# Rescheduling of the second half of the metaformer kernel: PSUM ring order, per-engine program order, one copy moved between engines, and finer counts for the root spread

A Trainium2 kernel in raw Bass, reviewed for correctness before it was run.

## The reference

~~~python
import numpy as np
import jax
import jax.numpy as jnp
def _softmax(x, axis=-1):
    return jax.nn.softmax(x, axis=axis)
def _gelu(x):
    return jax.nn.gelu(x, approximate=True)
def _silu(x):
    return jax.nn.silu(x)
def _sigmoid(x):
    return jax.nn.sigmoid(x)
def _layernorm(x, axis=-1, eps=1e-05):
    m = jnp.mean(x, axis=axis, keepdims=True)
    v = jnp.var(x, axis=axis, keepdims=True)
    return (x - m) / jnp.sqrt(v + eps)
def _scatter_add(tgt, idx, src, axis=0):
    return tgt.at[idx].add(src)
def _segment_sum(src, seg, n):
    return jax.ops.segment_sum(src, seg, n)
kernel_name = 'mk_metaformer_d1_conv_nhwc128_r4_08b6ea'
def setup_inputs(seed: int=0):
    np.random.seed(seed)
    _w = jnp.asarray
    def _rec_inputs():
        import jax
        import jax.numpy as jnp
        _gk = jax.random.key(seed)
        x = -0.000125 + 0.9999 * jax.random.normal(jax.random.fold_in(_gk, 1), (1, 128, 128, 32), jnp.float32)
        return x
    x = _rec_inputs()
    def _L0_conv_setup():
        import jax, jax.numpy as jnp
        import numpy as np
        D_PAIR = 32
        C = 32
        LN_EPS = 1e-05
        def _layernorm(x, w, b):
            m = jnp.mean(x, axis=-1, keepdims=True)
            v = jnp.var(x, axis=-1, keepdims=True)
            return (x - m) * jax.lax.rsqrt(v + LN_EPS) * w + b
        key = jax.random.key(seed)
        ks = jax.random.split(key, 12)
        B, N = (1, 128)
        Z_raw = jax.random.normal(ks[0], (B, N, N, D_PAIR), dtype=jnp.float32)
        Z_mask_row = jnp.ones((B, N, N), dtype=jnp.float32)
        s = 1.0 / np.sqrt(D_PAIR)
        return {'Z_raw': Z_raw, 'Z_mask_row': Z_mask_row, 'ln1_w': jnp.ones((D_PAIR,), jnp.float32), 'ln1_b': jnp.zeros((D_PAIR,), jnp.float32), 'lrp_w': jax.random.normal(ks[1], (2 * C, D_PAIR), jnp.float32) * s, 'lrp_b': jnp.zeros((2 * C,), jnp.float32), 'gate_w': jax.random.normal(ks[2], (2 * C, D_PAIR), jnp.float32) * (0.02 * s), 'gate_b': jnp.ones((2 * C,), jnp.float32), 'og_w': jax.random.normal(ks[3], (D_PAIR, D_PAIR), jnp.float32) * (0.02 * s), 'og_b': jnp.ones((D_PAIR,), jnp.float32), 'ln2_w': jnp.ones((C,), jnp.float32), 'ln2_b': jnp.zeros((C,), jnp.float32), 'op_w': jax.random.normal(ks[4], (D_PAIR, D_PAIR), jnp.float32) * (0.02 * s), 'out_bias': jnp.zeros((D_PAIR,), jnp.float32)}
    _L0_conv_all = _L0_conv_setup()
    _L0_conv_in = {k: v for k, v in _L0_conv_all.items() if k in ('Z_mask_row', 'ln1_w', 'ln1_b', 'lrp_w', 'lrp_b', 'gate_w', 'gate_b', 'og_w', 'og_b', 'ln2_w', 'ln2_b', 'op_w', 'out_bias')}
    del _L0_conv_all
    def _L0_ffn_setup():
        import jax, jax.numpy as jnp
        import numpy as np
        B, N, D, C, E, K = (8, 2048, 32, 32, 8, 2)
        key = jax.random.key(seed)
        k0, k1, k2 = jax.random.split(key, 3)
        x = jax.random.normal(k0, (B, N, D), dtype=jnp.float32)
        router_w = jax.random.normal(k1, (D, E), dtype=jnp.float32) * 0.05
        router_b = jnp.zeros((E,), dtype=jnp.float32)
        expert_w = jax.random.normal(k2, (E, D, C), dtype=jnp.float32) * (1.0 / np.sqrt(D))
        expert_b = jnp.zeros((E, C), dtype=jnp.float32)
        return {'x': x, 'router_w': router_w, 'router_b': router_b, 'expert_w': expert_w, 'expert_b': expert_b}
    _L0_ffn_all = _L0_ffn_setup()
    _L0_ffn_in = {k: v for k, v in _L0_ffn_all.items() if k in ('router_w', 'router_b', 'expert_w', 'expert_b')}
    del _L0_ffn_all
    return {'x': x, 'L0_conv_Z_mask_row': _L0_conv_in['Z_mask_row'], 'L0_conv_ln1_w': _L0_conv_in['ln1_w'], 'L0_conv_ln1_b': _L0_conv_in['ln1_b'], 'L0_conv_lrp_w': _L0_conv_in['lrp_w'], 'L0_conv_lrp_b': _L0_conv_in['lrp_b'], 'L0_conv_gate_w': _L0_conv_in['gate_w'], 'L0_conv_gate_b': _L0_conv_in['gate_b'], 'L0_conv_og_w': _L0_conv_in['og_w'], 'L0_conv_og_b': _L0_conv_in['og_b'], 'L0_conv_ln2_w': _L0_conv_in['ln2_w'], 'L0_conv_ln2_b': _L0_conv_in['ln2_b'], 'L0_conv_op_w': _L0_conv_in['op_w'], 'L0_conv_out_bias': _L0_conv_in['out_bias'], 'L0_ffn_router_w': _L0_ffn_in['router_w'], 'L0_ffn_router_b': _L0_ffn_in['router_b'], 'L0_ffn_expert_w': _L0_ffn_in['expert_w'], 'L0_ffn_expert_b': _L0_ffn_in['expert_b']}
def reference(x, L0_conv_Z_mask_row, L0_conv_ln1_w, L0_conv_ln1_b, L0_conv_lrp_w, L0_conv_lrp_b, L0_conv_gate_w, L0_conv_gate_b, L0_conv_og_w, L0_conv_og_b, L0_conv_ln2_w, L0_conv_ln2_b, L0_conv_op_w, L0_conv_out_bias, L0_ffn_router_w, L0_ffn_router_b, L0_ffn_expert_w, L0_ffn_expert_b):
    import jax
    import jax.numpy as jnp
    def _L0_conv_ref(Z_raw, Z_mask_row, ln1_w, ln1_b, lrp_w, lrp_b, gate_w, gate_b, og_w, og_b, ln2_w, ln2_b, op_w, out_bias):
        import jax, jax.numpy as jnp
        import numpy as np
        D_PAIR = 32
        C = 32
        LN_EPS = 1e-05
        def _layernorm(x, w, b):
            m = jnp.mean(x, axis=-1, keepdims=True)
            v = jnp.var(x, axis=-1, keepdims=True)
            return (x - m) * jax.lax.rsqrt(v + LN_EPS) * w + b
        z = _layernorm(Z_raw, ln1_w, ln1_b)
        g = jax.nn.sigmoid(z @ gate_w.T + gate_b)
        proj = (z @ lrp_w.T + lrp_b) * Z_mask_row[..., None] * g
        left, right = jnp.split(proj, 2, axis=-1)
        tri = jnp.einsum('bikc,bjkc->bijc', left, right)
        go = jax.nn.sigmoid(tri @ og_w.T + og_b)
        z2 = _layernorm(tri, ln2_w, ln2_b) @ op_w.T
        return tri + go * (z2 + out_bias)
    def _L0_ffn_ref(x, router_w, router_b, expert_w, expert_b):
        import jax, jax.numpy as jnp
        import numpy as np
        B, N, D, C, E, K = (8, 2048, 32, 32, 8, 2)
        router_probs = jax.nn.softmax(x @ router_w + router_b, axis=-1)
        top_p, top_i = jax.lax.top_k(router_probs, K)
        top_p = top_p / jnp.sum(top_p, axis=-1, keepdims=True)
        expert_out = jnp.einsum('bnd,edc->bnec', x, expert_w) + expert_b
        gathered = jnp.take_along_axis(expert_out, top_i[..., None], axis=2)
        return jnp.einsum('bnk,bnkc->bnc', top_p, gathered)
    def _gn(v, G=32, eps=1e-05):
        B_, H_, W_, C_ = v.shape
        g = v.reshape(B_, H_, W_, G, C_ // G)
        m = jnp.mean(g, axis=(1, 2, 4), keepdims=True)
        s = jnp.var(g, axis=(1, 2, 4), keepdims=True)
        return ((g - m) / jnp.sqrt(s + eps)).reshape(v.shape)
    def _ln_c(v, eps=1e-06):
        m = jnp.mean(v, axis=-1, keepdims=True)
        s = jnp.var(v, axis=-1, keepdims=True)
        return (v - m) / jnp.sqrt(s + eps)
    def _ln_t(v, eps=1e-05):
        m = jnp.mean(v, axis=-1, keepdims=True)
        s = jnp.var(v, axis=-1, keepdims=True)
        return (v - m) / jnp.sqrt(s + eps)
    def _to_tokens(v):
        B_, H_, W_, C_ = v.shape
        return v.reshape(B_, H_ * W_, C_)
    def _from_tokens(t, like):
        return t.reshape(like.shape)
    x = x + _L0_conv_ref(_ln_c(x), L0_conv_Z_mask_row, L0_conv_ln1_w, L0_conv_ln1_b, L0_conv_lrp_w, L0_conv_lrp_b, L0_conv_gate_w, L0_conv_gate_b, L0_conv_og_w, L0_conv_og_b, L0_conv_ln2_w, L0_conv_ln2_b, L0_conv_op_w, L0_conv_out_bias)
    t = _to_tokens(x)
    t = t + _L0_ffn_ref(_ln_t(t), L0_ffn_router_w, L0_ffn_router_b, L0_ffn_expert_w, L0_ffn_expert_b)
    x = _from_tokens(t, x)
    return x
_drawn_inputs = setup_inputs
def setup_inputs(seed=0):
    import zlib
    import numpy as np
    out = dict(_drawn_inputs(seed))
    spreads = {'L0_conv_Z_mask_row': (1.0, 0.2),
     'L0_conv_ln1_w': (1.0, 0.2),
     'L0_conv_ln1_b': (0.0, 0.1),
     'L0_conv_lrp_b': (0.0, 0.1),
     'L0_conv_gate_b': (1.0, 0.2),
     'L0_conv_og_b': (1.0, 0.6),
     'L0_conv_ln2_w': (1.0, 0.6),
     'L0_conv_ln2_b': (0.0, 2.0),
     'L0_conv_out_bias': (0.0, 0.592),
     'L0_ffn_router_b': (0.0, 0.1),
     'L0_ffn_expert_b': (0.0, 0.8)}
    factors = {'L0_conv_gate_w': 5.398, 'L0_conv_og_w': 22.866, 'L0_conv_op_w': 8.0}
    for name, (base, spread) in spreads.items():
        noise = np.random.default_rng([zlib.crc32(name.encode()), seed]).standard_normal(out[name].shape)
        drawn = base * np.exp(spread * noise) if base else spread * noise
        out[name] = jnp.asarray(drawn.astype(out[name].dtype))
    for name, factor in factors.items():
        out[name] = (out[name] * factor).astype(out[name].dtype)
    return out
~~~

## The kernel before

This version passed the check below.

Parts that the change does not touch are left out, as marked.

~~~python
from contextlib import ExitStack
import concourse.bass as bass
from concourse import mybir
P = 128
N = 128
C = 32
E = 8
R = P // C
F1 = 4 * C
G = 8
JG = N // G
W = JG * C
CH = JG // R
PARTS = 3
HG = G // 2
WARM = 9
STAY_WARM = 12
LN_C_EPS = 1e-6
LN_EPS = 1e-5
ALU = mybir.AluOpType
ACT = mybir.ActivationFunctionType
F32 = mybir.dt.float32
BF16 = mybir.dt.bfloat16
I32 = mybir.dt.int32
AX_X = mybir.AxisListType.X
HEAD = [("centre", P), ("z_scale", 1), ("z_bias", 1)]
NORM = [("ident", P), ("slot_mean", C), ("slot_first", P)]
EARLY = [("w1", F1), ("b1", F1), ("ln1_w", 1), ("ln1_b", 1), ("against_first", P), ("first", P)]
LATE = [("mask", N), ("w4", R * 2 * C), ("router", R * E), ("expert", 2 * C), ("expert_b", 2 * C),
        ("ln2_w", 1), ("ln2_b", 1), ("og_b", 1), ("out_b", 1), ("sel", 2 * R * P), ("slot", P),
        ("slot_bias", HG * C)]
CHOICE = [("pairs", P), ("versus", P), ("from_second", 1), ("beats", C), ("parts", PARTS * P)]
# ... lines 33 to 38 left out
def bass_metaformer(nc, x_F, head, norm, early, late, choice, out):
# ... lines 40 to 44 left out
    with ExitStack() as ctx:
        def sb(name, width, dt=F32):
            return ctx.enter_context(nc.sbuf_tensor(name, [P, width], dt))
        def sem(name):
            return ctx.enter_context(nc.semaphore(name))
        def grid(ap, inner=C):
            return ap.rearrange("p (j c) -> p j c", c=inner)
        ps = ctx.enter_context(nc.psum_tensor("ps", [P, 8, 512], F32))
# ... lines 53 to 94 left out
        def ecp(name):
            a, w = ecol[name]
            return early_sb[:, a:a + w]
        def lcp(name):
            a, w = lcol[name]
            return late_sb[:, a:a + w]
# ... lines 101 to 199 left out
        block = ctx.enter_context(nc.Block())
        def prod(slot, n):
            return (prod1, work)[slot][:, n * W:(n + 1) * W]
        POOL_N = [0, 2, 5]
        VECTOR_N = [n for n in range(2 * R) if n not in POOL_N]
# ... lines 205 to 213 left out
            return parts[h][:, part * W:(part + 1) * W]
        def col(tile, g):
            return tile[:, g * W:(g + 1) * W]
        def square_home(g):
            return col(gates, g % 4)
        def x1_square_home(g):
            homes = (rootT[0][:, :], logitF[1][:, :], w1[:, :], rootF[0][:, :])
            return col(ring, g) if g < HG else homes[g % HG]
        def by_chunk(tile, inner):
            return tile.rearrange("p (q g x) -> p g q x", q=CH, g=HG, x=C)[:, :, :, 0:inner]
        def by_group(tile, inner):
            return tile.rearrange("p (g q x) -> p g q x", g=HG, q=CH, x=inner)
        RING = [("t", 0), ("t", 1), ("g", 0), ("t", 2), ("t", 3), ("g", 1), ("g", 2), ("g", 3), ("root", 0), ("g", 4),
                ("g", 5), ("z", 0), ("z", 1), ("z", 2), ("z", 3), ("var", 0), ("logit", 0), ("root", 1),
                ("p", 0), ("p", 1), ("p", 2), ("p", 3), ("std", 0), ("wins", 0), ("back", 0), ("lead", 0), ("g", 6),
                ("g", 7), ("z", 4), ("z", 5), ("z", 6), ("z", 7), ("w", 0), ("var", 1), ("logit", 1), ("w", 1),
                ("w", 2), ("w", 3), ("std", 1), ("p", 4), ("p", 5), ("p", 6), ("p", 7), ("wins", 1), ("back", 1),
                ("lead", 1), ("y", 0), ("y", 1), ("w", 4), ("w", 5), ("y", 2), ("y", 3), ("w", 6), ("w", 7), ("y", 4),
                ("y", 5), ("y", 6), ("y", 7)]
        HELD = 4
        BY_VECTOR = [1, 3, 6, 7]
        CLOSED_BY_VECTOR = [1, 3, 7]
        X1_COPIED_BY_VECTOR = [1, 3, 5]
        def ring_bank(job):
            return ps[:, RING.index(job) % 4, :]
        def turn_bank(g):
            return ring_bank(("t", g)) if g < HG else ps[:, HELD + g % HG, :]
        def ring_wait(eng, job):
            k = RING.index(job)
            if k < 4:
                return
            kind, n = RING[k - 4]
            if kind == "t":
                if n in BY_VECTOR:
                    eng.wait_ge(s_f4v, BY_VECTOR.index(n) + 1)
                else:
                    eng.wait_ge(s_f4, copied_by_scalar(n))
                return
            if kind == "z":
                x1_copied(eng, n)
                return
            done = {"g": s_gs, "root": s_rf, "var": s_sf, "std": s_r5, "logit": s_lf,
                    "p": s_cmp, "wins": s_rm, "back": s_r2f, "lead": s_gap, "w": s_wf, "y": s_yf}[kind]
            eng.wait_ge(done, n + 1)
        def x1_copied(eng, *groups):
            by_vector = [sum(n <= g for n in X1_COPIED_BY_VECTOR) for g in groups if g in X1_COPIED_BY_VECTOR]
            by_scalar = [sum(n <= g and n not in X1_COPIED_BY_VECTOR for n in range(G))
                         for g in groups if g not in X1_COPIED_BY_VECTOR]
            if by_vector:
                eng.wait_ge(s_zfv, max(by_vector))
# ... lines 264 to 275 left out
        HN = N // 2
# ... lines 277 to 291 left out
        MASKED_BY_VECTOR = [3, 7, 11, 15]
        VAR_BANK, ROOT_BANK, W1_BANK = 4, 6, 5
        STD_BANK = [5, 7]
# ... lines 295 to 328 left out
        def _(pool):
# ... lines 330 to 339 left out
            pool.wait_ge(s_late, 16)
            pool.tensor_scalar(w4in[:, :], lcp("w4")[:, P:2 * P], lcp("ln2_w"), None, ALU.mult).then_inc(s_p2, 1)
            def masked(u):
                if u in MASKED_BY_VECTOR:
# ... lines 344 to 356 left out
            def residual(g):
                triF_ready(pool, g)
                pool.wait_ge(s_x[g], 16)
                pool.tensor_tensor(col(xi, g), col(xi, g), col(triF, g), ALU.add).then_inc(s_resp, 1)
            def closed(g):
                pool.wait_ge(s_ug, g + 1)
                pool.wait_ge(s_resp, g + 1)
# ... lines 364 to 378 left out
            centred4(6)
            closed(0)
            centred4(7)
            closed(2)
            for g in range(4, G):
                residual(g)
            root_of_each(0)
            for g in range(4, G - 1):
                closed(g)
            def product(g, *numbers):
                for n in numbers:
                    a = POOL_N.index(n)
                    if a == 0:
                        wait(pool, s_y, g - 1)
                    pool.wait_ge(s_wc, len(POOL_N) * g + (a + 1))
                    pool.wait_ge(s_xr[g // 2][token_of(n)], 16 * R)
                    pool.tensor_tensor(prod(g % 2, n), wcopy[:, a * W:(a + 1) * W], xrep(g, token_of(n)),
                                       ALU.mult).then_inc(s_pp, 1)
            product(0, *POOL_N)
            root_of_each(1)
            for g in range(1, G):
                product(g, *POOL_N)
        @block.scalar
        def _(act):
            def load_roots():
                act.activation(warm_root[:, :], eps[:, :], ACT.Sqrt)
            def load_gates():
                act.activation(warm_root[:, :], eps[:, :], ACT.Sigmoid)
            def x_square(g):
                act.wait_ge(s_az, g + 1)
                act.activation(col(triF, g), ps[:, x_bank(g), :], ACT.Square).then_inc(s_asq, 1)
            def x_std(h):
                act.wait_ge(s_av, h + 1)
                act.activation(stdF[h][:, :], ps[:, VAR_BANK, :], ACT.Sqrt, bias=eps1[:, :],
                               scale=1.0 + LN_EPS).then_inc(s_as, 1)
            def x_root_copy(h):
                act.wait_ge(s_art, h + 1)
                act.activation(rootF[h][:, :], ps[:, ROOT_BANK, :], ACT.Copy).then_inc(s_arf, 1)
            def gate(u):
                act.wait_ge(s_proj, u + 1)
# ... lines 419 to 437 left out
            for b in range(0, 8, 2):
                act.wait_ge(s_tri, b + 1)
                for to, product in zip(tri_channels(b), product_channels(b)):
                    act.activation(to, product, ACT.Copy).then_inc(s_trs, 1)
            def triF_copy(g):
                act.wait_ge(s_t4, g + 1)
                act.activation(col(triF, g), turn_bank(g), ACT.Copy).then_inc(s_f4, 1)
            def square4(g):
                act.wait_ge(s_cen, g + 1)
                act.activation(square_home(g), square_home(g), ACT.Square).then_inc(s_tsq, 1)
            def out_gate(g):
                act.wait_ge(s_g, g + 1)
                act.activation(col(xk, g), ring_bank(("g", g)), ACT.Sigmoid, bias=lcp("og_b")).then_inc(s_gs, 1)
            def tri_std(h):
                act.wait_ge(s_tvar, HG * (h + 1))
                act.activation(std[:, h * HN:(h + 1) * HN], ssum[:, h * HN:(h + 1) * HN], ACT.Sqrt,
                               bias=eps[:, :], scale=1.0 / C).then_inc(s_tstd, 1)
            def root_copy(h):
                act.wait_ge(s_rt, h + 1)
                act.activation(rootF[h][:, :], ring_bank(("root", h)), ACT.Copy).then_inc(s_rf, 1)
            def x1_square(g):
                act.wait_ge(s_z, g + 1)
                act.activation(x1_square_home(g), ring_bank(("z", g)), ACT.Square).then_inc(s_q5, 1)
            def x1_copy(g):
                act.wait_ge(s_z, g + 1)
                act.activation(col(triF, g), ring_bank(("z", g)), ACT.Copy).then_inc(s_zf, 1)
            def x1_std(h):
                act.wait_ge(s_v5, h + 1)
                act.activation(stdF[h][:, :], ring_bank(("var", h)), ACT.Sqrt, bias=eps[:, :]).then_inc(s_sf, 1)
            def logit_copy(h):
                act.wait_ge(s_l, h + 1)
                act.activation(logitF[h][:, :], ring_bank(("logit", h)), ACT.Copy).then_inc(s_lf, 1)
            def root_back_copy(h):
                act.wait_ge(s_r2, h + 1)
                act.activation(root2F[h][:, :], ring_bank(("back", h)), ACT.Copy).then_inc(s_r2f, 1)
            def probabilities(h):
                act.wait_ge(s_gap, h + 1)
                act.activation(weight[h][:, :], weight[h][:, :], ACT.Sigmoid).then_inc(s_sig, 1)
            def round_part(h, part):
                act.wait_ge(s_rem[h], part + 1)
                act.activation(weight_part(h, part), weight[h][:, :], ACT.Copy).then_inc(s_part[h], 1)
            def w3_copy(g):
                act.wait_ge(s_wt, g + 1)
                act.activation(col(w3F, g), ring_bank(("w", g)), ACT.Copy).then_inc(s_wf, 1)
            def weights_copy(g, a):
                act.wait_ge(s_wb, 8 * g + (POOL_N[a] + 1))
                wait(act, s_pp, len(POOL_N) * g + (a + 1 - len(POOL_N)))
                act.activation(wcopy[:, a * W:(a + 1) * W], ps[:, HELD + POOL_N[a] % 4, :], ACT.Copy)\
                   .then_inc(s_wc, 1)
            triF_copy(0)
            square4(0)
            triF_copy(2)
            out_gate(0)
            square4(1)
            out_gate(1)
            square4(2)
            square4(3)
# ... lines 495 to 500 left out
            square4(5)
            out_gate(2)
            out_gate(3)
            out_gate(4)
            square4(6)
            out_gate(5)
            load_roots()
            x1_square(0)
            square4(7)
            x1_square(1)
            x1_copy(0)
            x1_square(2)
            x1_square(3)
            x1_copy(2)
            tri_std(1)
            x1_std(0)
            root_copy(1)
            logit_copy(0)
            load_gates()
            out_gate(6)
            root_back_copy(0)
            probabilities(0)
            out_gate(7)
            load_roots()
            round_part(0, 0)
            x1_square(4)
            round_part(0, 1)
            x1_copy(4)
            x1_square(5)
            round_part(0, 2)
            x1_square(6)
            x1_copy(6)
            w3_copy(0)
            x1_square(7)
            x1_copy(7)
            weights_copy(0, 0)
            weights_copy(0, 1)
            x1_std(1)
            w3_copy(1)
            weights_copy(0, 2)
            logit_copy(1)
            w3_copy(2)
            w3_copy(3)
            weights_copy(1, 0)
            weights_copy(1, 1)
            root_back_copy(1)
            weights_copy(1, 2)
            load_gates()
            probabilities(1)
            weights_copy(2, 0)
            weights_copy(2, 1)
            round_part(1, 0)
            weights_copy(2, 2)
            round_part(1, 1)
            weights_copy(3, 0)
            round_part(1, 2)
            weights_copy(3, 1)
            weights_copy(3, 2)
            w3_copy(4)
            w3_copy(5)
            for g in range(4, G):
                for a in range(len(POOL_N)):
                    weights_copy(g, a)
                if g == 4:
                    w3_copy(6)
                    w3_copy(7)
        @block.tensor
        def _(pe):
            def keep_warm(bank, count):
                for _ in range(count):
                    pe.matmul(ps[:, bank, :], ones_b[:, :], warm[:, :], start=True, stop=True)
            pe.wait_ge(s_ones, 2)
            keep_warm(6, WARM)
            def centre_x(g):
# ... lines 575 to 577 left out
                if 4 <= g < G - 1:
                    pe.wait_ge(s_azc, g - 3)
                pe.matmul(ps[:, x_bank(g), :], centre, col(xi, g), start=True, stop=True).then_inc(s_az, 1)
            def x_variance(h):
                if h == 0:
# ... lines 583 to 586 left out
                for g in range(HG):
                    m = pe.matmul(ps[C * g:C * g + C, VAR_BANK, :], ncp("slot_mean"), col(triF, HG * h + g),
                                  start=True, stop=True)
                m.then_inc(s_av, 1)
            def x_turn_std(h):
# ... lines 592 to 602 left out
            def x_spread(h):
# ... lines 604 to 608 left out
                for g in range(HG):
                    rows = slice(C * g, C * g + C)
                    pe.matmul(ps[:, spread_bank(HG * h + g), :], ncp("slot_first")[rows, :], rootF[h][rows, :],
                              start=True, stop=True).then_inc(s_arb, 1)
            def first_weights():
                pe.wait_ge(s_lnb, 2)
                pe.wait_ge(s_arp, 1)
                pe.matmul(ps[:, W1_BANK, 0:F1], ecp("against_first"), w1in[:, :], start=True, stop=False)
                pe.matmul(ps[:, W1_BANK, 0:F1], lnb[:, :], ecp("w1"), start=False, stop=True).then_inc(s_brow, 1)
            def project(u):
                if u < 4:
# ... lines 620 to 652 left out
            for to, left, right in ((ps[:, 3, 0:P], centre, w4in[:, :]),
                                    (ps[:, 3, P:P + 1], lcp("w4")[:, P:2 * P], lcp("ln2_b")),
                                    (ps[:, 2, 0:2 * C], ecp("against_first"), lcp("expert"))):
                pe.matmul(to, left, right, start=True, stop=True).then_inc(s_brow, 1)
            keep_warm(0, 4)
            pe.wait_ge(s_lr, 2 * G)
            for c in range(C):
                if c == 8:
                    pe.wait_ge(s_w4, 1)
                m = pe.matmul(ps[:, c // 4, (c % 4) * N:(c % 4 + 1) * N], lr[:, (C + c) * N:(C + c + 1) * N],
                              lr[:, c * N:(c + 1) * N], start=True, stop=True)
                if c % 4 == 3:
                    m.then_inc(s_tri, 1)
            def turn_tri(g):
# ... lines 667 to 671 left out
                t.then_inc(s_t4, 1)
            def out_gate(g):
                triF_ready(pe, g)
                ring_wait(pe, ("g", g))
                pe.matmul(ring_bank(("g", g)), lcp("w4")[:, 0:P], col(triF, g), start=True, stop=True).then_inc(s_g, 1)
            def turn_root(h):
                pe.wait_ge(s_rpad, h + 1)
                ring_wait(pe, ("root", h))
                for q in range(CH):
                    t = pe.transpose(ring_bank(("root", h))[:, q * P:(q + 1) * P], rootT[h][:, q * P:(q + 1) * P],
                                     ident)
                t.then_inc(s_rt, 1)
            def slot_rows(g):
                return slice(C * g, C * g + C)
            def spread_root(h):
                pe.wait_ge(s_rf, h + 1)
                if h == 0:
                    triF_ready(pe, HG + 1)
                    triF_ready(pe, G - 1)
                else:
                    pe.wait_ge(s_ug, HG)
                for g in range(HG):
                    m = pe.matmul(ps[:, HELD + g, :], lcp("slot")[slot_rows(g), :], rootF[h][slot_rows(g), :],
                                  start=True, stop=True)
                m.then_inc(s_rb, 1)
            def update(g):
                pe.wait_ge(s_ts, g + 1)
                pe.matmul(ps[:, HELD + g % HG, :], w4U[:, :], col(tri, g), start=True, stop=True).then_inc(s_u, 1)
            def centre_x1(g):
                if g in CLOSED_BY_VECTOR:
                    pe.wait_ge(s_x1v, CLOSED_BY_VECTOR.index(g) + 1)
                else:
                    pe.wait_ge(s_x1, sum(n <= g and n not in CLOSED_BY_VECTOR for n in range(G)))
                ring_wait(pe, ("z", g))
                pe.matmul(ring_bank(("z", g)), centre, col(xi, g), start=True, stop=True).then_inc(s_z, 1)
            def variance(h):
                pe.wait_ge(s_q5, HG * (h + 1))
                ring_wait(pe, ("var", h))
                for g in range(HG):
                    m = pe.matmul(ring_bank(("var", h))[slot_rows(g), :], ncp("slot_mean"), x1_square_home(HG * h + g),
                                  start=True, stop=True)
                m.then_inc(s_v5, 1)
            def turn_std(h):
                ring_wait(pe, ("std", h))
                for q in range(CH):
                    t = pe.transpose(ring_bank(("std", h))[:, q * P:(q + 1) * P], stdF[h][:, q * P:(q + 1) * P], ident)
                t.then_inc(s_st, 1)
            def logits(h):
                x1_copied(pe, *range(HG * h, HG * h + HG))
                ring_wait(pe, ("logit", h))
                for g in range(HG):
                    pe.matmul(ring_bank(("logit", h))[slot_rows(g), :], lcp("router"), col(triF, HG * h + g),
                              start=True, stop=False)
            def logit_bias(h):
                pe.wait_ge(s_sf, h + 1)
                for g in range(HG):
                    m = pe.matmul(ring_bank(("logit", h))[slot_rows(g), :], lcp("slot_bias")[:, C * g:C * g + C],
                                  stdF[h][:, :], start=False, stop=True)
                m.then_inc(s_l, 1)
            def pair_differences(h):
                pe.wait_ge(s_lf, h + 1)
                for g in range(HG):
                    ring_wait(pe, ("p", HG * h + g))
                    pe.matmul(ring_bank(("p", HG * h + g)), ccp("pairs")[slot_rows(g), :], logitF[h][slot_rows(g), :],
                              start=True, stop=True).then_inc(s_d, 1)
            def wins(h):
                ring_wait(pe, ("wins", h))
                pe.wait_ge(s_w4, 2)
                for g in range(HG):
# ... lines 741 to 744 left out
            def turn_root_back(h):
                pe.wait_ge(s_r5e, h + 1)
                ring_wait(pe, ("back", h))
                for q in range(CH):
                    t = pe.transpose(ring_bank(("back", h))[:, q * P:(q + 1) * P], rootE[:, q * P:(q + 1) * P], ident)
                t.then_inc(s_r2, 1)
            def lead(h):
                pe.wait_ge(s_top, h + 1)
                ring_wait(pe, ("lead", h))
                pe.matmul(ring_bank(("lead", h)), ccp("versus"), weight[h][:, :], start=True, stop=True)\
                    .then_inc(s_q, 1)
            def turn_weights(*groups):
                pe.wait_ge(s_part[groups[0] // HG], PARTS)
                for g in groups:
                    ring_wait(pe, ("w", g))
                for part in range(PARTS):
                    at = C + part * P
                    for g in groups:
                        m = pe.matmul(ring_bank(("w", g)), beats_b[slot_rows(g % HG), at:at + P],
                                      weight_part(g // HG, part)[slot_rows(g % HG), :],
                                      start=(part == 0), stop=(part == PARTS - 1))
                        if part == PARTS - 1:
# ... lines 767 to 770 left out
            turn_tri(1)
            out_gate(0)
            turn_tri(2)
            turn_tri(3)
            out_gate(1)
            for g in range(4, G):
                turn_tri(g)
            out_gate(2)
            out_gate(3)
            ring_wait(pe, ("root", 0))
            keep_warm(RING.index(("root", 0)) % 4, 6)
            turn_root(0)
            out_gate(4)
            spread_root(0)
            pe.wait_ge(s_w4, 2)
            update(0)
            update(1)
            out_gate(5)
            update(2)
            update(3)
            for g in range(4):
                centre_x1(g)
            variance(0)
            logits(0)
            turn_root(1)
            logit_bias(0)
            spread_root(1)
            pair_differences(0)
            update(4)
            update(5)
            turn_std(0)
            wins(0)
            out_gate(6)
            turn_root_back(0)
            lead(0)
            update(6)
            update(7)
            out_gate(7)
            def used_before(numbers, n):
                if n >= 4:
                    return sum(m <= n - 4 for m in numbers)
                return sum(m <= n + 4 for m in numbers) - len(numbers)
            def spread(g, *numbers):
                for n in numbers:
                    if (n + 4) % 8 in POOL_N:
                        wait(pe, s_wc, len(POOL_N) * g + used_before(POOL_N, n))
                    else:
                        wait(pe, s_pr, len(VECTOR_N) * g + used_before(VECTOR_N, n))
                    pe.matmul(ps[:, HELD + n % 4, :], selb[slot_rows(n % R), n * P:(n + 1) * P],
                              col(w3F, g)[slot_rows(n % R), :], start=True, stop=True).then_inc(s_wb, 1)
            def sum_experts(g, h):
                if h == 0:
                    ring_wait(pe, ("y", g))
                pe.wait_ge(s_pr, len(VECTOR_N) * g + sum(n < R * (h + 1) for n in VECTOR_N))
                pe.wait_ge(s_pp, len(POOL_N) * g + sum(n < R * (h + 1) for n in POOL_N))
                for r in range(R):
                    m = pe.matmul(ring_bank(("y", g))[C * r:C * r + C, :], wexp[:, h * C:(h + 1) * C],
                                  prod(g % 2, R * h + r), start=(h == 0), stop=(h == 1))
                if h == 1:
                    m.then_inc(s_y, 1)
            def spread_first(g):
                pe.wait_ge(s_wf, g + 1)
                spread(g, 0, 1)
            ring_wait(pe, ("z", 4))
            keep_warm(RING.index(("z", 4)) % 4, 4)
            centre_x1(4)
            for g in (5, 6):
                ring_wait(pe, ("z", g))
                keep_warm(RING.index(("z", g)) % 4, 3)
                centre_x1(g)
            turn_weights(0)
            centre_x1(7)
            spread_first(0)
            spread(0, 2, 3)
            variance(1)
            logits(1)
            spread(0, 4, 5, 6, 7)
            logit_bias(1)
            turn_weights(1, 2, 3)
            turn_std(1)
            spread_first(1)
            spread(1, 2, 3)
            pair_differences(1)
            spread(1, 4, 5, 6, 7)
            turn_root_back(1)
            wins(1)
            sum_experts(0, 0)
            lead(1)
            sum_experts(0, 1)
            for g in range(2, G):
                spread_first(g)
                spread(g, 2, 3)
                if g == 3:
                    turn_weights(4, 5)
                sum_experts(g - 1, 0)
                spread(g, 4, 5, 6, 7)
                sum_experts(g - 1, 1)
                if g == 4:
                    turn_weights(6, 7)
            sum_experts(G - 1, 0)
            sum_experts(G - 1, 1)
        @block.vector
        def _(dve):
            def z_copied(g):
                if g == 0:
# ... lines 876 to 922 left out
            dve.wait_ge(s_brow, 4)
            dve.tensor_tensor(wexp[:, :], ps[:, 2, 0:2 * C], lcp("expert_b"), ALU.add)
            dve.tensor_tensor(cb[:, :], ps[:, 3, P:P + 1], lcp("out_b"), ALU.add)
            dve.tensor_copy(w4U[:, :], ps[:, 3, 0:P]).then_inc(s_w4, 1)
            dve.tensor_copy(selb[:, :], lcp("sel"))
            dve.wait_ge(s_choice, 16)
            at = ccol["beats"][0]
            dve.tensor_copy(beats_b[:, :], choice_sb[:, at:at + C + PARTS * P]).then_inc(s_w4, 1)
            for b in range(1, 8, 2):
                dve.wait_ge(s_tri, b + 1)
                for to, product in zip(tri_channels(b), product_channels(b)):
                    dve.tensor_copy(to, product).then_inc(s_trd, 1)
            def half_of(stat, n):
                return stat[:, n * HN:(n + 1) * HN]
# ... lines 937 to 939 left out
                dve.wait_ge(s_tsum, 2 * p + 2)
                at = slice(2 * p * JG, (2 * p + 2) * JG)
                dve.tensor_scalar(nmean[:, at], ssum[:, at], -1.0 / C, None, ALU.mult).then_inc(s_tmean, 1)
            def triF_copy(g):
                dve.wait_ge(s_t4, g + 1)
                dve.tensor_copy(col(triF, g), turn_bank(g)).then_inc(s_f4v, 1)
            def tri_squares(g):
                dve.wait_ge(s_tsq, g + 1)
                dve.tensor_reduce(ssum[:, g * JG:(g + 1) * JG], grid(square_home(g)), AX_X, ALU.add)\
                   .then_inc(s_tvar, 1)
            def tri_root(h):
                dve.wait_ge(s_clear, 4)
                dve.wait_ge(s_tstd, h + 1)
                dve.reciprocal(by_chunk(rootT[h][:, :], R), by_group(half_of(std, h), R)).then_inc(s_rpad, 1)
            def tri_scaled(g):
                dve.wait_ge(s_rb, g // HG + 1)
                triF_ready(dve, g)
                dve.tensor_tensor(col(tri, g), ps[:, HELD + g % HG, :], col(triF, g), ALU.mult).then_inc(s_ts, 1)
            def gated_update(g):
                dve.wait_ge(s_u, g + 1)
                dve.wait_ge(s_gs, g + 1)
                dve.scalar_tensor_tensor(out=col(xk, g), in0=ps[:, HELD + g % HG, :], scalar=cb[:, 0:1],
                                         in1=col(xk, g), op0=ALU.add, op1=ALU.mult).then_inc(s_ug, 1)
            def closed(g):
                dve.wait_ge(s_ug, g + 1)
                dve.wait_ge(s_resp, g + 1)
                dve.tensor_tensor(col(xi, g), col(xi, g), col(xk, g), ALU.add).then_inc(s_x1v, 1)
            def x1_copy(g):
                dve.wait_ge(s_q5, g + 1)
                dve.tensor_copy(col(triF, g), ring_bank(("z", g))).then_inc(s_zfv, 1)
            def x1_root(h):
                dve.wait_ge(s_st, h + 1)
                dve.reciprocal(half_of(root5, h), ring_bank(("std", h))[:, 0:W:E]).then_inc(s_r5, 1)
            dve.wait_ge(s_trs, 8)
            dve.wait_ge(s_trd, 8)
# ... lines 975 to 981 left out
            triF_copy(3)
            tri_squares(0)
            tri_squares(1)
            tri_sum(4)
            tri_squares(2)
            tri_sum(5)
            tri_squares(3)
            tri_mean(2)
            tri_root(0)
            triF_copy(6)
            triF_copy(7)
            tri_sum(6)
            tri_sum(7)
            tri_mean(3)
            tri_scaled(0)
            tri_scaled(1)
            tri_scaled(2)
            gated_update(0)
            tri_scaled(3)
            gated_update(1)
            closed(1)
            gated_update(2)
            gated_update(3)
            closed(3)
            tri_squares(4)
            tri_squares(5)
            x1_copy(1)
            tri_squares(6)
            tri_squares(7)
            x1_copy(3)
            tri_root(1)
            def compared(n):
                dve.wait_ge(s_d, n + 1)
                dve.tensor_scalar(col(won, n % HG), ring_bank(("p", n)), 0.0, None, ALU.is_ge).then_inc(s_cmp, 1)
            def of_top_two(h, values, to):
                return dve.scalar_tensor_tensor(out=to, in0=ring_bank(("wins", h)), scalar=ccp("from_second"),
                                                in1=values, op0=ALU.is_ge, op1=ALU.mult)
            def top_two(h):
                dve.wait_ge(s_cnt, h + 1)
                of_top_two(h, logitF[h][:, :], weight[h][:, :]).then_inc(s_top, 1)
            def lead_scaled(h):
                dve.wait_ge(s_q, h + 1)
                dve.wait_ge(s_r2f, h + 1)
                dve.tensor_tensor(weight[h][:, :], ring_bank(("lead", h)), root2F[h][:, :], ALU.mult)\
                   .then_inc(s_gap, 1)
            def top_two_roots(h):
# ... lines 1028 to 1032 left out
            def remainder(h, part):
                dve.wait_ge(s_part[h], part + 1)
                dve.tensor_tensor(weight[h][:, :], weight[h][:, :], weight_part(h, part), ALU.subtract)\
                   .then_inc(s_rem[h], 1)
            def product(g, *numbers):
                for n in numbers:
                    if n == VECTOR_N[0]:
                        wait(dve, s_y, g - 1)
                    dve.wait_ge(s_xr[g // 2][token_of(n)], 16 * R)
                    dve.wait_ge(s_wb, 8 * g + (n + 1))
                    dve.tensor_tensor(prod(g % 2, n), ps[:, HELD + n % 4, :], xrep(g, token_of(n)),
                                      ALU.mult).then_inc(s_pr, 1)
            def add_x1(g):
                dve.wait_ge(s_y, g + 1)
                dve.tensor_tensor(col(xi, g), ring_bank(("y", g)), col(xi, g), ALU.add).then_inc(s_yf, 1)
            tri_scaled(4)
            tri_scaled(5)
            for n in range(HG):
                compared(n)
            x1_root(0)
            tri_scaled(6)
            top_two(0)
            tri_scaled(7)
            gated_update(4)
            lead_scaled(0)
            top_two_roots(0)
            gated_update(5)
            weigh(0)
            gated_update(6)
            remainder(0, 0)
            gated_update(7)
            remainder(0, 1)
            closed(7)
            x1_copy(5)
            product(0, *VECTOR_N)
            product(1, *VECTOR_N[0:2])
            x1_root(1)
            for n in range(HG, G):
                compared(n)
            product(1, VECTOR_N[2])
            top_two(1)
            product(1, *VECTOR_N[3:5])
            lead_scaled(1)
            top_two_roots(1)
            add_x1(0)
            weigh(1)
            product(2, *VECTOR_N[0:2])
            remainder(1, 0)
            product(2, *VECTOR_N[2:4])
            remainder(1, 1)
            product(2, VECTOR_N[4])
            add_x1(1)
            product(3, *VECTOR_N)
            add_x1(2)
            for g in range(4, G):
                product(g, *VECTOR_N)
                add_x1(g - 1)
            add_x1(G - 1)
_OUT = ((1, N, N, C), "float32")
def kernel(**inputs):
    import numpy as _np
    import concourse.bacc as _bacc
    from concourse import mybir as _mybir
    from concourse.bass_utils import run_bass_kernel_spmd as _run
    a = {k.replace("L0_conv_", "").replace("L0_ffn_", ""): _np.asarray(v) for k, v in inputs.items()}
    f32 = a["x"].dtype
    def blocks(m):
        out = _np.zeros((R, m.shape[0], R, m.shape[1]), f32)
# ... lines 1101 to 1103 left out
    def rows(v, times=1):
        return _np.tile(v, times)[None, :].repeat(P, axis=0)
    def column(v):
        return _np.tile(v, R)[:, None]
# ... lines 1108 to 1113 left out
    sel = sel.reshape(P, 2 * R * P)
    slot = _np.zeros((R, C, R, C), f32)
    slot_mean = _np.zeros((R, C, C), f32)
    for r in range(R):
        slot[:, r, r, :] = 1.0
        slot_mean[r, :, E * r:E * r + E] = 1.0 / C
    slot, slot_mean = slot.reshape(P, P), slot_mean.reshape(P, C)
    slot_bias = _np.zeros((R, C, R, R, E), f32)
    for g in range(R):
# ... lines 1123 to 1144 left out
    from_second = _np.tile(E - 2.0 - _np.arange(E), R * R).astype(f32)[:, None]
# ... lines 1146 to 1155 left out
    fields = {
        "centre": centre, "z_scale": 1.0 - head_row, "z_bias": head_row,
        "ident": ident, "slot_mean": slot_mean, "slot_first": slot_first.reshape(P, P),
        "w1": _np.tile(w1, (R, 1)), "b1": _np.tile(b1, (R, 1)), "ln1_w": column(a["ln1_w"]), "ln1_b": column(a["ln1_b"]),
# ... lines 1160 to 1180 left out
    args = [nc.dram_tensor(n, v.shape, _mybir.dt.from_np(v.dtype), kind="ExternalInput").ap()
            for n, v in arrays.items()]
    out = nc.dram_tensor("out_0", (N, N * C), _mybir.dt.from_np(_np.dtype(_OUT[1])), kind="ExternalOutput").ap()
# ... lines 1184 to 1189 left out
~~~

## The change

The change overlaps the end of the triangle block with the mixture-of-experts block more tightly. Weight turning, spreading and the first expert sums move ahead of the second half's routing, and the ring of four PSUM banks is re-ordered to match. The copy of centred group 7 moves from the Scalar engine to the Vector engine. `spread_root` signals each bank separately so that `tri_scaled` can start on the first bank while the others are still being written.

~~~diff
--- before.py
+++ after.py
@@ -225,16 +225,16 @@
             return tile.rearrange("p (g q x) -> p g q x", g=HG, q=CH, x=inner)
         RING = [("t", 0), ("t", 1), ("g", 0), ("t", 2), ("t", 3), ("g", 1), ("g", 2), ("g", 3), ("root", 0), ("g", 4),
                 ("g", 5), ("z", 0), ("z", 1), ("z", 2), ("z", 3), ("var", 0), ("logit", 0), ("root", 1),
                 ("p", 0), ("p", 1), ("p", 2), ("p", 3), ("std", 0), ("wins", 0), ("back", 0), ("lead", 0), ("g", 6),
-                ("g", 7), ("z", 4), ("z", 5), ("z", 6), ("z", 7), ("w", 0), ("var", 1), ("logit", 1), ("w", 1),
-                ("w", 2), ("w", 3), ("std", 1), ("p", 4), ("p", 5), ("p", 6), ("p", 7), ("wins", 1), ("back", 1),
-                ("lead", 1), ("y", 0), ("y", 1), ("w", 4), ("w", 5), ("y", 2), ("y", 3), ("w", 6), ("w", 7), ("y", 4),
+                ("z", 4), ("g", 7), ("z", 5), ("z", 6), ("z", 7), ("w", 0), ("w", 1), ("w", 2), ("w", 3), ("var", 1),
+                ("logit", 1), ("std", 1), ("y", 0), ("p", 4), ("p", 5), ("p", 6), ("p", 7), ("wins", 1), ("back", 1),
+                ("lead", 1), ("y", 1), ("w", 4), ("w", 5), ("y", 2), ("y", 3), ("w", 6), ("w", 7), ("y", 4),
                 ("y", 5), ("y", 6), ("y", 7)]
         HELD = 4
         BY_VECTOR = [1, 3, 6, 7]
         CLOSED_BY_VECTOR = [1, 3, 7]
-        X1_COPIED_BY_VECTOR = [1, 3, 5]
+        X1_COPIED_BY_VECTOR = [1, 3, 5, 7]
         def ring_bank(job):
             return ps[:, RING.index(job) % 4, :]
         def turn_bank(g):
             return ring_bank(("t", g)) if g < HG else ps[:, HELD + g % HG, :]
@@ -394,10 +394,12 @@
                     pool.wait_ge(s_xr[g // 2][token_of(n)], 16 * R)
                     pool.tensor_tensor(prod(g % 2, n), wcopy[:, a * W:(a + 1) * W], xrep(g, token_of(n)),
                                        ALU.mult).then_inc(s_pp, 1)
             product(0, *POOL_N)
+            product(1, *POOL_N[0:2])
             root_of_each(1)
-            for g in range(1, G):
+            product(1, *POOL_N[2:3])
+            for g in range(2, G):
                 product(g, *POOL_N)
         @block.scalar
         def _(act):
             def load_roots():
@@ -520,35 +522,34 @@
             out_gate(6)
             root_back_copy(0)
             probabilities(0)
             out_gate(7)
+            round_part(0, 0)
             load_roots()
-            round_part(0, 0)
             x1_square(4)
             round_part(0, 1)
             x1_copy(4)
             x1_square(5)
             round_part(0, 2)
             x1_square(6)
+            w3_copy(0)
             x1_copy(6)
-            w3_copy(0)
             x1_square(7)
-            x1_copy(7)
             weights_copy(0, 0)
+            w3_copy(1)
             weights_copy(0, 1)
             x1_std(1)
-            w3_copy(1)
             weights_copy(0, 2)
             logit_copy(1)
             w3_copy(2)
+            weights_copy(1, 0)
             w3_copy(3)
-            weights_copy(1, 0)
             weights_copy(1, 1)
+            weights_copy(1, 2)
+            weights_copy(2, 0)
             root_back_copy(1)
-            weights_copy(1, 2)
             load_gates()
             probabilities(1)
-            weights_copy(2, 0)
             weights_copy(2, 1)
             round_part(1, 0)
             weights_copy(2, 2)
             round_part(1, 1)
@@ -690,11 +691,10 @@
                     triF_ready(pe, G - 1)
                 else:
                     pe.wait_ge(s_ug, HG)
                 for g in range(HG):
-                    m = pe.matmul(ps[:, HELD + g, :], lcp("slot")[slot_rows(g), :], rootF[h][slot_rows(g), :],
-                                  start=True, stop=True)
-                m.then_inc(s_rb, 1)
+                    pe.matmul(ps[:, HELD + g, :], lcp("slot")[slot_rows(g), :], rootF[h][slot_rows(g), :],
+                              start=True, stop=True).then_inc(s_rb, 1)
             def update(g):
                 pe.wait_ge(s_ts, g + 1)
                 pe.matmul(ps[:, HELD + g % HG, :], w4U[:, :], col(tri, g), start=True, stop=True).then_inc(s_u, 1)
             def centre_x1(g):
@@ -790,23 +790,23 @@
             update(3)
             for g in range(4):
                 centre_x1(g)
             variance(0)
+            turn_root(1)
             logits(0)
-            turn_root(1)
+            spread_root(1)
             logit_bias(0)
-            spread_root(1)
             pair_differences(0)
             update(4)
             update(5)
             turn_std(0)
             wins(0)
             out_gate(6)
             turn_root_back(0)
             lead(0)
+            out_gate(7)
             update(6)
             update(7)
-            out_gate(7)
             def used_before(numbers, n):
                 if n >= 4:
                     return sum(m <= n - 4 for m in numbers)
                 return sum(m <= n + 4 for m in numbers) - len(numbers)
@@ -841,24 +841,30 @@
             turn_weights(0)
             centre_x1(7)
             spread_first(0)
             spread(0, 2, 3)
+            turn_weights(1, 2)
             variance(1)
+            spread(0, 4, 5, 6, 7)
             logits(1)
-            spread(0, 4, 5, 6, 7)
             logit_bias(1)
-            turn_weights(1, 2, 3)
-            turn_std(1)
             spread_first(1)
             spread(1, 2, 3)
+            turn_std(1)
+            turn_weights(3)
+            spread(1, 4, 5, 6, 7)
+            sum_experts(0, 0)
+            sum_experts(0, 1)
             pair_differences(1)
-            spread(1, 4, 5, 6, 7)
+            spread_first(2)
+            spread(2, 2, 3)
             turn_root_back(1)
             wins(1)
-            sum_experts(0, 0)
+            sum_experts(1, 0)
             lead(1)
-            sum_experts(0, 1)
-            for g in range(2, G):
+            spread(2, 4, 5, 6, 7)
+            sum_experts(1, 1)
+            for g in range(3, G):
                 spread_first(g)
                 spread(g, 2, 3)
                 if g == 3:
                     turn_weights(4, 5)
@@ -951,9 +957,9 @@
                 dve.wait_ge(s_clear, 4)
                 dve.wait_ge(s_tstd, h + 1)
                 dve.reciprocal(by_chunk(rootT[h][:, :], R), by_group(half_of(std, h), R)).then_inc(s_rpad, 1)
             def tri_scaled(g):
-                dve.wait_ge(s_rb, g // HG + 1)
+                dve.wait_ge(s_rb, g + 1)
                 triF_ready(dve, g)
                 dve.tensor_tensor(col(tri, g), ps[:, HELD + g % HG, :], col(triF, g), ALU.mult).then_inc(s_ts, 1)
             def gated_update(g):
                 dve.wait_ge(s_u, g + 1)
@@ -1002,15 +1008,13 @@
             closed(1)
             gated_update(2)
             gated_update(3)
             closed(3)
-            tri_squares(4)
-            tri_squares(5)
+            for g in range(4, G):
+                tri_squares(g)
             x1_copy(1)
-            tri_squares(6)
-            tri_squares(7)
+            tri_root(1)
             x1_copy(3)
-            tri_root(1)
             def compared(n):
                 dve.wait_ge(s_d, n + 1)
                 dve.tensor_scalar(col(won, n % HG), ring_bank(("p", n)), 0.0, None, ALU.is_ge).then_inc(s_cmp, 1)
             def of_top_two(h, values, to):
@@ -1044,46 +1048,46 @@
                                       ALU.mult).then_inc(s_pr, 1)
             def add_x1(g):
                 dve.wait_ge(s_y, g + 1)
                 dve.tensor_tensor(col(xi, g), ring_bank(("y", g)), col(xi, g), ALU.add).then_inc(s_yf, 1)
-            tri_scaled(4)
-            tri_scaled(5)
+            for g in range(4, G):
+                tri_scaled(g)
             for n in range(HG):
                 compared(n)
             x1_root(0)
-            tri_scaled(6)
+            gated_update(4)
             top_two(0)
-            tri_scaled(7)
-            gated_update(4)
+            gated_update(5)
             lead_scaled(0)
             top_two_roots(0)
-            gated_update(5)
+            gated_update(6)
             weigh(0)
-            gated_update(6)
+            gated_update(7)
             remainder(0, 0)
-            gated_update(7)
+            closed(7)
             remainder(0, 1)
-            closed(7)
             x1_copy(5)
-            product(0, *VECTOR_N)
-            product(1, *VECTOR_N[0:2])
+            product(0, VECTOR_N[0])
+            x1_copy(7)
+            product(0, *VECTOR_N[1:5])
+            product(1, *VECTOR_N)
             x1_root(1)
+            add_x1(0)
             for n in range(HG, G):
                 compared(n)
-            product(1, VECTOR_N[2])
             top_two(1)
-            product(1, *VECTOR_N[3:5])
+            product(2, *VECTOR_N[0:2])
             lead_scaled(1)
             top_two_roots(1)
-            add_x1(0)
+            product(2, VECTOR_N[2])
             weigh(1)
-            product(2, *VECTOR_N[0:2])
+            add_x1(1)
+            product(2, VECTOR_N[3])
             remainder(1, 0)
-            product(2, *VECTOR_N[2:4])
+            product(2, VECTOR_N[4])
+            product(3, VECTOR_N[0])
             remainder(1, 1)
-            product(2, VECTOR_N[4])
-            add_x1(1)
-            product(3, *VECTOR_N)
+            product(3, *VECTOR_N[1:5])
             add_x1(2)
             for g in range(4, G):
                 product(g, *VECTOR_N)
                 add_x1(g - 1)
~~~

## The check

The check is the build for the chip, then a run in the instruction-level simulator with its race detector on. The run must end, and the outputs must be finite and agree with the reference within bounds. The ways it can end:

A. it passes
B. a data race: two accesses to the same memory (SBUF, PSUM or DRAM) that nothing orders, a PSUM bank conflict among them
C. a semaphore race: a wait that different increments can meet, or an increment or clear that is not ordered with a wait and can change what the wait sees
D. deadlock or hang: instructions wait on each other for ever, whether the build finds the cycle, the simulator stops, or the run times out
E. NaN or inf turns up in an output or on the way
F. wrong values: finite, but they differ from the reference by more than the check allows
G. a read of memory that was never written or still holds another tile's data, or an access out of bounds
H. the build refuses the kernel: no space, an operand or instruction that the hardware rules do not allow, or a check of the builder such as low-precision accumulation
I. the chip stops the program with an error

## The review, before the run

**Ring order against PE order (highest risk).** `ring_bank` gives job k bank k % 4, and `ring_wait` waits only for job k-4. PE must therefore issue each bank's jobs in RING order. From index 16 on:
- Bank 0: logit0, p2, back0, g7, w0, var1, p4, wins1, w4, w6, y6.
- Bank 1: root1, p3, lead0, z5, w1, logit1, p5, back1, w5, w7, y7.
- Bank 2: p0, std0, g6, z6, w2, std1, p6, lead1, y2, y4.
- Bank 3: p1, wins0, z4, z7, w3, y0, p7, y1, y3, y5.

The new PE program issues each list in this order. `turn_weights(0)` precedes `centre_x1(7)`, but they use banks 0 and 3. From y1 at index 47 the ring is unchanged.

**New predecessors.**
- g7 waits for back0 (`s_r2f` ≥ 1), and z4 waits for wins0 (`s_rm` ≥ 1).
- w1, w2 and w3 wait for the copies of z5, z6 and z7.
- var1 waits for `s_wf` ≥ 1, logit1 for 2, std1 for 3 and y0 for 4.
- p6 waits for `s_r5` ≥ 2, p7 for `s_yf` ≥ 1 and y1 for `s_cmp` ≥ 8.

Each count is produced in order by one engine. The Trainium skill's PSUM page makes any two engines on one bank and quadrant a collision, so these waits matter, and they cover the last reader.

**Group 7 copy.** `x1_copied` derives its counts from the list, giving `s_zfv` = 4 and `s_zf` = 4. Vector's `x1_copy(7)` waits for `s_q5` ≥ 8, so the Scalar square has left bank 3. w3 waits for that copy. `logits(1)` waits for both counts.

**`s_rb`.** It now rises by 4 per half, and `tri_scaled(g)` waits for g + 1, at most 8. Banks 4 to 7 are distinct. `spread_root(1)` still waits for `s_ug` ≥ 4. Row-tiled matmuls with one increment each already exist in `spread` and `pair_differences`, and matmuls complete in program order.

**Deadlock, first half.**
- `turn_root(1)` needs `tri_root(1)`, which needs `tri_std(1)`. That needs squares 4 to 7 and Scalar's x1 work, and none of it needs `x1_copy(3)`.
- `spread_root(1)` needs `root_copy(1)`, which Scalar runs before `logit_copy(0)`.
- `gated_update(4)` before `top_two(0)` needs `update(4)`, which PE issues before `wins(0)`.
- `remainder(0,1)` needs `round_part(0,1)`, then z4, then Pool's `closed(4)` with `s_ug` ≥ 5, already reached.

**Deadlock, second half.**
- `spread(0,6)` needs `s_wc` ≥ 2, behind `w3_copy(1)`. `turn_weights(1, 2)` is already issued.
- `spread(1,6)` needs `s_wc` ≥ 5, behind `w3_copy(3)`. `turn_weights(3)` is already issued.
- p7 waits for `add_x1(0)`. Vector reaches it after `product(1)` (`s_wb` ≥ 16, issued) and `x1_root(1)`.
- `sum_experts(1, 0)` needs `s_pp` ≥ 5, which Pool reaches before `root_of_each(1)`.
- `spread(2,6)` needs `s_wc` ≥ 8, behind `probabilities(1)`, hence `lead_scaled(1)`. `lead(1)` is issued first.
- `add_x1(1)` needs `sum_experts(1, 1)`, with `s_pr` ≥ 10 and `s_pp` ≥ 6. Both are reached.
- `turn_weights(4, 5)` needs `remainder(1,1)`, behind `product(3,1)` with `s_wb` ≥ 26. `spread(3,1)` is already issued.

**Reuse.** Products stay in (g, n) order on both engines, and so do Scalar's `weights_copy` calls, so the counts used by `spread` still name the right instruction. Product buffers wait for `s_y` ≥ g - 1. `wcopy` waits for `s_pp` ≥ 3g + a - 2. The first four of `spread(0, ...)` have no bank wait, but `centre_x1(7)` before them requires `closed(7)`, which follows every `gated_update`. `logitF[1]` is overwritten only after `variance(1)`. `rootE` is rewritten only after std1, which PE issues after `turn_root_back(0)`.

**Accumulation.** The `logits`/`logit_bias` pair and the y groups stay open only across writes to other banks.

**Numerics.** The arithmetic is unchanged. Copy is a filler function in every table set, so moving `load_roots` past `round_part(0, 0)` is harmless.

**Least trusted place.** `turn_weights(3)` now runs after `spread(1, 2, 3)`, so group 1 products in `work` may overlap PE's reads of `parts[0]`. Likewise `turn_std(1)` may overlap them. Both are safe unless those tiles share storage, and the allocations are not shown. A hidden wait on `s_rb` would be the other exposure.

A 84%, B 7%, C 1%, D 4%, E 1%, F 2%, G 1%, H 0%, I 0%.

Forecast: A

## The result

The version passed the check. It also gave the right result on a Trainium2 chip.

## An earlier try

An earlier version of this change failed with a data race:

~~~text
PsumBankConflict: PSUM bank conflict (core 0): PE WRITE(ps) and the earlier Activation READ(ps) both use PSUM bank 4, partitions 0-31, and nothing orders them: the earlier instruction is Activation instruction #108 and engine PE is only synchronized with Activation instructions through #106. Two engines may not access one 2048-byte PSUM bank within the same 32-partition quadrant at the same time, reads included and whether or not their bytes overlap (here partitions 0-127 on Activation and 0-127 on PE): the bank is one single-ported RAM per partition and the hardware does not arbitrate. On trn2 the NEFF runs to completion and NRT reports TRAINIUM_NC_ERROR_TYPE_PSUM_COLLISION (NRT_EXEC_COMPLETED_WITH_ERR, code 1004), a colliding read can return corrupted data and a colliding Activation or DVE write is mostly dropped; measured for every pairing of a PE write, an Activation read or write and a DVE read or write in one block, clean across quadrants and across banks. Order the two with a semaphore wait, or put them on different banks. (neuron-cc's scheduler fences such pairs, in a pass concourse does not run; Tile serializes the accesses to each PSUM bank.)
[cut]
~~~

From that version to this one:

~~~diff
--- before.py
+++ after.py
@@ -860,20 +860,18 @@
             turn_root_back(1)
             wins(1)
             sum_experts(1, 0)
             lead(1)
             spread(2, 4, 5, 6, 7)
             sum_experts(1, 1)
             for g in range(3, G):
                 spread_first(g)
                 spread(g, 2, 3)
-                spread_first(g)
-                spread(g, 2, 3)
                 if g == 3:
                     turn_weights(4, 5)
                 sum_experts(g - 1, 0)
                 spread(g, 4, 5, 6, 7)
                 sum_experts(g - 1, 1)
                 if g == 4:
                     turn_weights(6, 7)
             sum_experts(G - 1, 0)
             sum_experts(G - 1, 1)
@@ -1084,20 +1082,18 @@
             weigh(1)
             add_x1(1)
             product(2, VECTOR_N[3])
             remainder(1, 0)
             product(2, VECTOR_N[4])
             product(3, VECTOR_N[0])
             remainder(1, 1)
             product(3, *VECTOR_N[1:5])
             add_x1(2)
-            product(3, *VECTOR_N)
-            add_x1(2)
             for g in range(4, G):
                 product(g, *VECTOR_N)
                 add_x1(g - 1)
             add_x1(G - 1)
 _OUT = ((1, N, N, C), "float32")
 def kernel(**inputs):
     import numpy as _np
     import concourse.bacc as _bacc
     from concourse import mybir as _mybir
~~~

## Which parts matter

Each of these was run through the same check:

- the change without its part at lines 229 to 236 (from `("g", 7), ("z", 4), ("z", 5), ("z", 6), ("z", 7), ("w", 0), ("var", 1)`) of the kernel before: deadlocked ("DeadlockException: Deadlock detected! / simulate(): machine quiescent with 12 timeline(s) still parked — deadlock: /   core 0 I-1030: parked on SemWait { wait: SyncWait { sync_type: semaphore, id: 165, ant_name: Some("z_ready"), wait_mode: sem_ge_imm, wait_value: Some(5), wait_reg: None }, receive_overhead_ns: 12 }")
- the change without its part at lines 532 to 696 (from `x1_copy(6)`) of the kernel before: deadlocked ("DeadlockException: Deadlock detected! / simulate(): machine quiescent with 21 timeline(s) still parked — deadlock: /   core 0 I-1500: parked on SemWait { wait: SyncWait { sync_type: semaphore, id: 152, ant_name: Some("tri_root_spread"), wait_mode: sem_ge_imm, wait_value: Some(2), wait_reg: None }, receive_overhead_ns: 11 }")
- the change without its part at lines 845 to 955 (from `variance(1)`) of the kernel before: failed with a data race ("PsumBankConflict: PSUM bank conflict (core 0): DVE READ(ps) and the earlier PE WRITE(ps) both use PSUM bank 5, partitions 0-31, and nothing orders them: the earlier instruction is PE instruction #207 and engine DVE is only synchronized with PE instructions through #206. Two engines may not access one 2048-byte PSUM bank within the same 32-partition quadrant at the same time, reads included and whether or not their bytes overlap (here partitions 0-127 on PE and 0-127 on DVE): the bank is one single-ported RAM per partition and the hardware does not arbitr")

## Why

The change moves several pairs of statements that must agree with each other. Three runs each reverted one group of changed lines, and each failed.

**Root spread, increment side.** `spread_root` now increments `s_rb` after each of its four matmuls, and `tri_scaled` has `dve.wait_ge(s_rb, g + 1)`. Half 0 covers counts 1 to 4 and half 1 covers 5 to 8.

With lines 532 to 696 reverted, `s_rb` rose once per half while the new wait stayed. On Vector, `tri_scaled(0)` passes and `tri_scaled(1)` needs 2. In PE order, `spread_root(0)` and `update(0)` come first. `update(1)` then waits for `s_ts` ≥ 2, which `tri_scaled(1)` must give, and `spread_root(1)` comes only after that. The run stopped on "tri_root_spread" with wait value 2, which fits.

**Root spread, wait side.** With lines 845 to 955 reverted, the wait became `g // HG + 1` against four increments. `tri_scaled(1)` then passes at 1, which is the matmul into bank 4, and reads `HELD + 1` = 5. The report names a DVE read and a PE write of bank 5, with DVE synchronized one PE instruction short. This is the same pairing broken from the other side.

**Group 7 copy.** Adding 7 to `X1_COPIED_BY_VECTOR` makes `x1_copied` ask for `s_zfv` ≥ 4, and Scalar owes only copies 0, 2, 4 and 6.

With lines 229 to 236 reverted, the old list asks for `s_zf` ≥ 5 for group 7. In the old ring, w1 sits four places after z7. PE therefore parks at `turn_weights(1, 2)`, and Scalar has no fifth copy to give. The reported wait is 5 on "z_ready". The declaration of that name is not printed, so its match with `s_zf` is inferred from the count and from reading. Scalar also waits for 5 on `s_z`, in `x1_square(4)`, but PE issues `centre_x1(4)` before `turn_weights(1, 2)`.

**Ring order.** The same revert also restored the old ring, which holds a cycle further on. There y0 follows p7 in its bank and waits for `s_cmp` ≥ 8. The new PE program issues `sum_experts(0, 0)` before `pair_differences(1)`. By reading, this would deadlock even with the new copy list (not run). In the new ring y0 follows w3, which is already copied, and p7 waits for `add_x1(0)`. Vector reaches `add_x1(0)` before `compared(7)`.

**Banks 4 to 7 and the earlier try.** A spread of number n waits only for the reader of the number four before it. A second `spread(3, 0)` repeats the wait `s_pr` ≥ 13, which concerns number 4 of group 2. Nothing makes it wait for Scalar's `weights_copy(3, 0)`, which reads number 0 from bank 4. The earlier try had `spread_first(g)` and `spread(g, 2, 3)` twice in the loop, and it failed on an Activation read and a PE write of bank 4.

The instruction gap fits as well. `spread(3, 1)` waits for `s_wc` ≥ 9, which is `weights_copy(2, 2)`. Scalar then runs `round_part(1, 1)` and `weights_copy(3, 0)`, two instructions later. The absolute numbers cannot be counted because lines are omitted.

Removing the duplicates restored one spread and one product per number, so `8 * g + (n + 1)` and the counts built on `len(VECTOR_N) * g` name the right instructions again.

**What is not settled.** Each revert covered several edits and stopped at the first failure. The Scalar reorder, the Pool split of `product(1, ...)` and most of the Vector interleaving were never tested alone. Storage behind `parts` and the bodies of `root_of_each`, `top_two_roots` and `weigh` are not printed. The passing run is the evidence for those.

## On a chip

The simulator's detector asks whether anything orders two accesses. The Trainium skill's PSUM page says that colliding reads near the edge of the overlap can be wrong even without the error being raised, so one clean chip run would not prove ordering by itself. Here the detector was silent and the chip result was also right; no timing on the chip is shown.

## The review in hindsight

The forecast was right. The deciding step was listing each ring bank's jobs and matching them to PE's order, together with the counts "giving `s_zfv` = 4 and `s_zf` = 4" and "`tri_scaled(g)` waits for g + 1, at most 8". The runs with parts left out failed on the root-spread count, from either side, and on what fits the group-7 copy count.

The places named least trusted, storage sharing between `work` and `parts[0]` and a hidden wait on `s_rb`, raised no error in the run.

One thin spot is the line on `spread(0, ...)`. The review checked the first use of banks 4 to 7 and that products stay in order. It did not say that the scheme depends on each number being spread exactly once, which is what the earlier try broke.

## What to carry to other kernels

When a semaphore's increments are made finer, change every wait in the same edit. Too few increments for the new wait deadlocked here, and too many for the old wait let a reader into a bank whose write nothing ordered before the read. When a job moves to another engine, recount both engines' totals at each wait derived from the list. Where a bank's wait names only the previous use four places back, check that the issue order matches the table and that each job is issued exactly once.
